# A change to a kernel

A Trainium2 kernel in Tile for eight cores. Each change is traced through the code before it is run; then its result is given, and at the end why.

## The inputs

From the reference program:

~~~python
kernel_name = 'mk_adj_resnorm_d2_adj_r2_9b1f3f'
~~~

The reference program's inputs, by name, type and shape, before any split over the cores:

~~~text
x: bfloat16 [8, 1024, 256]
adj: bfloat16 [1024, 1024]
L0_gnn_W: bfloat16 [256, 256]
L0_gnn_a: bfloat16 [512, 1]
L0_gnn_beta: bfloat16 [1]
L1_gnn_w3_w: bfloat16 [256, 512]
L1_gnn_w3_b: bfloat16 [256]
L1_gnn_u3_w: bfloat16 [256, 256]
L1_gnn_u3_b: bfloat16 [256]
L1_gnn_w4_w: bfloat16 [256, 512]
L1_gnn_w4_b: bfloat16 [256]
L1_gnn_w5_w: bfloat16 [256, 512]
L1_gnn_w5_b: bfloat16 [256]
L1_gnn_u5_w: bfloat16 [256, 256]
L1_gnn_u5_b: bfloat16 [256]
~~~

## The kernel

This version passes the check below.

~~~python
from contextlib import ExitStack
import concourse.bass as bass
import concourse.tile as tile
from concourse import mybir
from concourse.kernels.custom_comms.operand import get_peer_info
from concourse.libnrt import ArmIdentity
from concourse.masks import make_identity
F32 = mybir.dt.float32
BF = mybir.dt.bfloat16
HF = mybir.dt.float16
AF = mybir.ActivationFunctionType
OP = mybir.AluOpType
ET = mybir.EngineType
P = 128
N = 1024
D = 256
T = 8
H = 512
EPS = 1e-5
LAST_CHUNKS = [(0, 256), (256, 256), (512, 256), (768, 256)]
def input_shard_spec():
    return {"x": (("core_a", "core_b", "hbm"), None, None)}
def kernel(tc, ins, outs):
    nc = tc.nc
    x = ins["x"][0]
    adj = ins["adj"]
    out = outs[0]
    groups = [list(range(8))]
    with (
        tc.sbuf_pool(name="const", bufs=1) as cst,
        tc.sbuf_pool(name="state", bufs=1) as st,
        tc.sbuf_pool(name="work", bufs=2) as wk,
        tc.sbuf_pool(name="att", bufs=3) as at,
        tc.sbuf_pool(name="small", bufs=6) as sm,
        tc.psum_pool(name="psb", bufs=2) as psB,
        tc.psum_pool(name="psa", bufs=1) as psA,
        tc.manual_schedule(engines={ET.PE, ET.DVE, ET.Activation, ET.Pool, ET.SP}),
        ExitStack() as stack,
    ):
        x_nat = cst.tile([P, T, D], BF, name="x_nat")
        xr = x.rearrange("(t p) d -> p t d", p=P)
        w_nat = cst.tile([P, 2, D], BF, name="w_nat")
        arow = cst.tile([P, 512], BF, name="arow")
        nc.sync.dma_start(out=w_nat[:], in_=ins["L0_gnn_W"].rearrange("(k p) f -> p k f", p=P))
        nc.sync.dma_start(out=arow[:], in_=ins["L0_gnn_a"].rearrange("f o -> o f").broadcast_to([P, 512]))
        nc.sync.dma_start(out=x_nat[:, 0:4], in_=xr[:, 0:4])
        nc.sync.dma_start(out=x_nat[:, 4:8], in_=xr[:, 4:8])
        adj_nat = [cst.tile([P, N], BF, name=f"adj{t}") for t in range(T)]
        nc.sync.dma_start(out=adj_nat[0][:], in_=adj[0:P, :])
        beta = cst.tile([P, 1], BF, name="beta")
        nc.sync.dma_start(out=beta[:], in_=ins["L0_gnn_beta"].rearrange("(o f) -> o f", o=1).broadcast_to([P, 1]))
        pid = nc.sync.partition_id()
        adj_own = cst.tile([P, N], BF, name="adj_own")
        nc.sync.dma_start(out=adj_own[:], in_=adj[bass.ds(pid * P, P), :])
        wraw = {}
        for nm, w in (("L1_gnn_w4_w", 512), ("L1_gnn_u3_w", 256), ("L1_gnn_w5_w", 512), ("L1_gnn_u5_w", 256), ("L1_gnn_w3_w", 512)):
            wraw[nm] = cst.tile([P, 2, w], BF, name="raw_" + nm)
        def load_adj(*ts):
            for t in ts:
                nc.sync.dma_start(out=adj_nat[t][:], in_=adj[t * P:(t + 1) * P, :])
        def load_w(*nms):
            for nm in nms:
                nc.sync.dma_start(out=wraw[nm][:], in_=ins[nm].rearrange("(o p) i -> p o i", p=P))
        load_adj(1)
        load_w("L1_gnn_w4_w", "L1_gnn_u3_w")
        load_adj(2)
        load_w("L1_gnn_w5_w", "L1_gnn_u5_w", "L1_gnn_w3_w")
        load_adj(3, 4, 5)
        braw = cst.tile([P, 5, 2], BF, name="braw")
        for k, nm in enumerate(("L1_gnn_w3_b", "L1_gnn_u3_b", "L1_gnn_w4_b", "L1_gnn_w5_b", "L1_gnn_u5_b")):
            nc.sync.dma_start(out=braw[:, k, :], in_=ins[nm].rearrange("(o p) -> p o", p=P))
        load_adj(6, 7)
        ident = cst.tile([P, P], BF, name="ident")
        make_identity(nc, ident[:])
        warm = cst.tile([P, H], BF, name="warm")
        nc.vector.memset(warm[:], 0.0)
        nhalf = cst.tile([P, 4], F32, name="nhalf")
        nc.vector.memset(nhalf[:], -0.5)
        nident = cst.tile([P, P], BF, name="nident")
        nc.vector.tensor_scalar(nident[:], ident[:], -1.0, None, OP.mult)
        betaf = cst.tile([P, 1], F32, name="betaf")
        dgb = cst.tile([P, P], BF, name="dgb")
        bias_r = cst.tile([P, 2], F32, name="bias_r")
        bias_z = cst.tile([P, 2], F32, name="bias_z")
        bias_h = cst.tile([P, 2], F32, name="bias_h")
        adjT_own = cst.tile([P, T, P], BF, name="adjT_own")
        adjT = cst.tile([P, T, T, P], BF, name="adjT")
        wT = {k: cst.tile([P, 2, D], BF, name="wT_" + k) for k in ("w4", "u3", "d3", "w5", "u5")}
        xT = cst.tile([P, 2, N], BF, name="xT")
        hext = cst.tile([P, T, D], BF, name="hext")
        s1 = cst.tile([P, T], F32, name="s1")
        s1_02 = cst.tile([P, T], F32, name="s1_02")
        s2b08 = cst.tile([P, N], HF, name="s2b08")
        s2b02 = cst.tile([P, N], HF, name="s2b02")
        hN = [st.tile([P, T, D], BF, name=f"hN{s}") for s in range(3)]
        hT = [st.tile([P, 2, N], BF, name=f"hT{s}") for s in range(3)]
        every = [st.tile([P, 7, w // P, D], BF, name=f"every{i}") for i, (_, w) in enumerate(LAST_CHUNKS)]
        wp = psB.tile([P, H], F32, tag="hp", name="wp")
        for q in range(9):
            nc.tensor.matmul(wp[:], warm[:, 0:P], warm[:], start=True, stop=True)
        wa = cst.tile([P, 2, 2], F32, name="wa")
        wa1 = cst.tile([P, 2], BF, name="wa1")
        wa2b = cst.tile([P, 2, P], BF, name="wa2b")
        for a in (1, 0):
            for k in range(2):
                scr = wk.tile([P, D], F32, name="scr")
                nc.vector.tensor_tensor_reduce(scr[:], w_nat[:, k, :], arow[:, a * D:(a + 1) * D], 1.0, 0.0, OP.mult, OP.add, wa[:, k, a:a + 1])
                if a:
                    nc.vector.tensor_copy(wa2b[:, k, :], wa[:, k, 1:2].broadcast_to([P, P]))
        nc.vector.tensor_copy(wa1[:], wa[:, :, 0])
        for c in range(2):
            px = psB.tile([P, 2, H], BF, tag="tr", name="px")
            for k in range(2):
                for q in range(4):
                    nc.tensor.transpose(px[:, k, q * P:(q + 1) * P], x_nat[:, 4 * c + q, k * P:(k + 1) * P], ident[:])
            nc.vector.tensor_copy(xT[:, 0, c * H:(c + 1) * H], px[:, 0, :])
            nc.scalar.copy(xT[:, 1, c * H:(c + 1) * H], px[:, 1, :])
        ps1 = psA.tile([P, T], F32, tag="acc11", name="ps1")
        for c in range(2):
            cs = slice(c * H, (c + 1) * H)
            p2 = psB.tile([P, H], F32, tag="hp", name="p2")
            for k in range(2):
                nc.tensor.matmul(p2[:], wa2b[:, k, :], xT[:, k, cs], start=k == 0, stop=k == 1)
            nc.vector.tensor_scalar(s2b08[:, cs], p2[:], 0.8, None, OP.mult)
            nc.scalar.mul(s2b02[:, cs], p2[:], 0.2)
            for t in range(4 * c, 4 * c + 4):
                for k in range(2):
                    nc.tensor.matmul(ps1[:, t:t + 1], xT[:, k, t * P:(t + 1) * P], wa1[:, k:k + 1], start=k == 0, stop=k == 1)
        nc.vector.tensor_copy(s1[:], ps1[:])
        nc.vector.tensor_scalar(s1_02[:], ps1[:], 0.2, None, OP.mult)
        def x_times_w(i):
            ph = psA.tile([P, 2, D], F32, tag=f"acc{i % 2}{i // 2 % 2}", name="ph")
            for q in range(2):
                for k in range(2):
                    nc.tensor.matmul(ph[:, q, :], xT[:, k, (2 * i + q) * P:(2 * i + q + 1) * P], w_nat[:, k, :], start=k == 0, stop=k == 1)
            nc.scalar.copy(hext[:, 2 * i:2 * i + 2, :], ph[:])
        x_times_w(0)
        x_times_w(1)
        pt = psB.tile([P, T, P], BF, tag="tr", name="pt")
        for mt in range(T):
            nc.tensor.transpose(pt[:, mt, :], adj_own[:, mt * P:(mt + 1) * P], ident[:])
        nc.scalar.copy(adjT_own[:], pt[:])
        agc = ExitStack()
        cc = agc.enter_context(tc.collective(replica_groups=groups, shared_outs=[adjT[:]], sems=1))
        (ag_sem,) = cc.sems
        ag_inc = cc.remote_dma_broadcast_einops(adjT[:], adjT_own[:], remote_sem=ag_sem, repeat="R p t n -> S p R t n")
        ag_cc = cc
        x_times_w(2)
        spec = {
            "w4": [("L1_gnn_w4_w", 0, 1), ("L1_gnn_w4_w", 1, 1)],
            "u3": [("L1_gnn_u3_w", 0, 1)],
            "w5": [("L1_gnn_w5_w", 0, 1), ("L1_gnn_w5_w", 1, 1)],
            "u5": [("L1_gnn_u5_w", 0, 1)],
            "d3": [("L1_gnn_w3_w", 0, 1), ("L1_gnn_w3_w", 1, 1), ("L1_gnn_w4_w", 0, -1), ("L1_gnn_w4_w", 1, -1)],
        }
        def weights(key, slot):
            pw = psA.tile([P, 2, D], F32, tag=slot, name="pw")
            terms = spec[key]
            for ik in range(2):
                for o in range(2):
                    for q, (nm, half, sg) in enumerate(terms):
                        nc.tensor.matmul(pw[:, ik, o * P:(o + 1) * P], wraw[nm][:, o, half * D + ik * P:half * D + (ik + 1) * P],
                                         ident[:] if sg > 0 else nident[:], start=q == 0, stop=q == len(terms) - 1)
            nc.scalar.copy(wT[key][:], pw[:])
        es, nmxs, pes, dens, rdgs, peTs, hps, ags, rss, nbs, parts = ({} for _ in range(11))
        def leaky(t):
            es[t] = at.tile([P, N], HF, name="lk")
            nc.vector.tensor_scalar(es[t][:], s2b08[:], s1[:, t:t + 1], s1_02[:, t:t + 1], OP.add, OP.max)
        def leaky_add(t):
            nc.vector.tensor_tensor(es[t][:], es[t][:], s2b02[:], OP.add)
        def masked(t):
            e = at.tile([P, N], F32, name="e", bufs=2)
            mx = sm.tile([P, 1], F32, name="mx")
            nc.vector.tensor_tensor_reduce(e[:], es[t][:], adj_nat[t][:], 1.0, -3.0e38, OP.mult, OP.max, mx[:])
            nmx = sm.tile([P, 1], F32, name="nmx")
            nc.gpsimd.tensor_scalar(nmx[:], mx[:], -1.0, None, OP.mult)
            pe = at.tile([P, N], BF, name="pe")
            den = sm.tile([P, 1], F32, name="den")
            nc.scalar.activation(pe[:], e[:], AF.Exp, bias=nmx[:], accum_out=den[:])
            pes[t], dens[t] = pe, den
        def normaliser(t):
            dg = at.tile([P, P], BF, name="dg")
            rden = sm.tile([P, 1], F32, name="rden")
            nc.vector.reciprocal(rden[:], dens[t][:])
            if t >= 3:
                keep_hT(t - 3)
            nc.vector.tensor_scalar(dg[:], ident[:], rden[:], None, OP.mult)
            rdgs[t] = dg
        def turn(t, tail=False):
            peT = at.tile([P, T, P], BF, name="peT")
            for c in range(2):
                ptr = psB.tile([P, 4, P], F32, tag="tr", name="ptr")
                for j in range(4):
                    nc.tensor.matmul(ptr[:, j, :], pes[t][:, (4 * c + j) * P:(4 * c + j + 1) * P], rdgs[t][:], start=True, stop=True)
                if tail and c:
                    nc.vector.tensor_copy(peT[:, 4 * c:4 * c + 4, :], ptr[:])
                else:
                    nc.scalar.copy(peT[:, 4 * c:4 * c + 4, :], ptr[:])
            peTs[t] = peT
        def attend(t):
            hp = psB.tile([P, D], F32, tag="hp", name="hp")
            nc.tensor.matmul(hp[:], dgb[:], hext[:, t, :], start=True, stop=False)
            for j in range(T):
                nc.tensor.matmul(hp[:], peTs[t][:, j, :], hext[:, j, :], start=False, stop=j == T - 1)
            hps[t] = hp
        def elu_parts(t):
            m = at.tile([P, D], BF, name="m")
            nc.scalar.activation(m[:], hps[t][:], AF.Relu, scale=-1.0)
            ex = at.tile([P, D], BF, name="ex")
            nc.scalar.activation(ex[:], m[:], AF.Exp, scale=-1.0)
            parts[t] = (m, ex)
        def elu_sum(t, which):
            hp = hps[t]
            m, ex = parts[t]
            for q in which:
                nc.tensor.matmul(hp[:], ident[:], (x_nat[:, t, :], m[:], ex[:])[q], start=False, stop=q == 2, skip_group_check=True)
        def on_dve(t):
            return t % 2 == 1 or t >= 5
        def stats(t):
            ag = sm.tile([P, 1, 2], F32, name="ag")
            bn = sm.tile([P, 6], F32, name="bn")
            nc.vector.bn_stats(bn[:], hps[t][:])
            nc.vector.bn_aggr(ag[:, 0, :], bn[:])
            rs = rsqrt(nc, sm, ag, nhalf)
            rss[t], nbs[t] = rs, ag
        def norm_dve(t):
            nc.vector.tensor_scalar(hN[0][:, t, :], hps[t][:], nbs[t][:, 0, 0:1], rss[t][:, 0:1], OP.subtract, OP.mult)
        def norm(t):
            if on_dve(t):
                norm_dve(t)
            else:
                nb = sm.tile([P, 1], F32, name="nb")
                nc.gpsimd.tensor_scalar(nb[:], nbs[t][:, 0, 0:1], rss[t][:, 0:1], -1.0, OP.mult, OP.mult)
                nbs[t] = nb
                nc.scalar.activation(hN[0][:, t, :], hps[t][:], AF.Identity, bias=nbs[t][:], scale=rss[t][:, 0:1])
        pht = {}
        def turn_h(t):
            phT = psB.tile([P, 2, P], BF, tag="tr", name="phT")
            for k in range(2):
                nc.tensor.transpose(phT[:, k, :], hN[0][:, t, k * P:(k + 1) * P], ident[:])
            pht[t] = phT
        def keep_hT(t):
            nc.vector.tensor_copy(hT[0][:, :, t * P:(t + 1) * P], pht[t][:])
        acc = []
        def first_adj(t, cs=(0, 1)):
            if not acc:
                acc.extend(new_acc(psA))
            for c in cs:
                for k in range(2):
                    adj_mm(nc, acc, hN[0], adjT, t, k, c)
        leaky(0)
        for t in range(T):
            leaky_add(t)
            if t + 1 < T:
                leaky(t + 1)
            if t >= 2:
                elu_parts(t - 2)
            if t >= 1:
                normaliser(t - 1)
            if t >= 3:
                norm(t - 3)
            if t >= 1:
                turn(t - 1)
            if t >= 2:
                elu_sum(t - 2, (0, 1, 2))
            if t >= 5:
                first_adj(t - 5, (0,))
            masked(t)
            if t == 0:
                x_times_w(3)
                nc.gpsimd.tensor_copy(betaf[:], beta[:])
                nc.gpsimd.tensor_scalar(dgb[:], ident[:], betaf[:], None, OP.mult)
                weights("w4", "acc00")
            if t >= 2:
                stats(t - 2)
            if t == 1:
                weights("u3", "acc10")
                weights("w5", "acc01")
            if t == 2:
                weights("u5", "acc11")
            if t == 3:
                weights("d3", "acc00")
            if t == 4:
                nc.gpsimd.tensor_tensor(bias_z[:], braw[:, 0, :], braw[:, 1, :], OP.add)
                nc.gpsimd.tensor_tensor(bias_r[:], braw[:, 2, :], braw[:, 1, :], OP.add)
                nc.gpsimd.tensor_tensor(bias_h[:], braw[:, 3, :], braw[:, 4, :], OP.add)
                ag_cc.wait_inc(ag_sem, ag_inc, acquire=[adjT[:]])
                agc.close()
            if t >= 1:
                attend(t - 1)
            if t >= 3:
                turn_h(t - 3)
            if t >= 5:
                first_adj(t - 5, (1,))
        elu_parts(6)
        normaliser(7)
        turn(7, True)
        norm_dve(5)
        elu_sum(6, (0, 1, 2))
        turn_h(5)
        first_adj(3)
        attend(7)
        stats(6)
        keep_hT(5)
        first_adj(4, (0,))
        elu_parts(7)
        norm_dve(6)
        elu_sum(7, (0, 1))
        first_adj(4, (1,))
        elu_sum(7, (2,))
        stats(7)
        first_adj(5)
        turn_h(6)
        keep_hT(6)
        first_adj(6, (0,))
        norm_dve(7)
        turn_h(7)
        first_adj(6, (1,))
        first_adj(7)
        for ev in every:
            nc.gpsimd.memset(ev[:], 0.0)
        def new_aT():
            return [[wk.tile([P, H], BF, tag=f"aT{k}{c}", name=f"aT{k}{c}") for c in range(2)] for k in range(2)]
        aT = new_aT()
        evac(nc, aT, acc, 0)
        keep_hT(7)
        evac(nc, aT, acc, 1)
        fs = [slice(f * P, (f + 1) * P) for f in range(2)]
        class Chunk:
            def __init__(self, s, n0, w, a):
                self.s, self.n0, self.w, self.a = s, n0, w, a
                self.ns = slice(n0, n0 + w)
                self.last = s == 2
                if self.last:
                    self.hb = wk.tile([P, 2, w], BF, tag="hb", name="hb")
                    nc.gpsimd.tensor_tensor(self.hb[:], hT[2][:, :, self.ns], hT[0][:, :, self.ns], OP.add)
            def tiles(self, nm):
                w = self.w
                return [psB.tile([P, w], F32, tag=("tr", "hp")[f], name=f"{nm}{f}")[:] for f in range(2)]
            def mm(self, dst, key, src, start, stop, f):
                for k in range(2):
                    nc.tensor.matmul(dst[f], wT[key][:, k, fs[f]], src[k], start=start and k == 0, stop=stop and k == 1, skip_group_check=True)
            def u3(self):
                self.pr = self.tiles("pr")
                self.h = [hT[self.s][:, k, self.ns] for k in range(2)]
                for f in range(2):
                    self.mm(self.pr, "u3", self.h, True, False, f)
            def reset(self):
                w = self.w
                self.r, self.z, self.rh, self.hv, self.zh = (wk.tile([P, 2, w], BF, tag=nm, name=nm) for nm in ("r", "z", "rh", "hv", "zh"))
                for f in range(2):
                    self.mm(self.pr, "w4", self.a, False, True, f)
                    nc.scalar.activation(self.r[:, f, :], self.pr[f], AF.Sigmoid, bias=bias_r[:, f:f + 1])
                    nc.vector.tensor_tensor(self.rh[:, f, :], self.r[:, f, :], self.h[f], OP.mult)
                self.ph = self.tiles("ph")
                for f in range(2):
                    self.mm(self.ph, "w5", self.a, True, False, f)
            def update(self):
                for f in range(2):
                    self.mm(self.pr, "d3", self.a, False, True, f)
                    nc.scalar.activation(self.z[:, f, :], self.pr[f], AF.Sigmoid, bias=bias_z[:, f:f + 1])
                hfull = hT[self.s][:, :, self.ns]
                base = self.hb[:] if self.last else hfull
                nc.vector.tensor_tensor(self.zh[:], self.z[:], hfull, OP.mult)
                nc.vector.tensor_tensor(self.zh[:], base, self.zh[:], OP.subtract)
            def new_h(self):
                if self.last:
                    self.hn = wk.tile([P, 2, self.w], BF, tag="hn", name="hn")[:]
                else:
                    self.hn = hT[self.s + 1][:, :, self.ns]
                for f in range(2):
                    self.mm(self.ph, "u5", [self.rh[:, k, :] for k in range(2)], False, True, f)
                    nc.scalar.activation(self.hv[:, f, :], self.ph[f], AF.Tanh, bias=bias_h[:, f:f + 1])
                    nc.vector.tensor_tensor(self.hv[:, f, :], self.z[:, f, :], self.hv[:, f, :], OP.mult)
                    nc.vector.tensor_tensor(self.hn[:, f, :], self.hv[:, f, :], self.zh[:, f, :], OP.add)
            def back(self, pool, tag):
                nt = self.w // P
                self.pn = pool.tile([P, nt, D], BF, tag=tag, name="pn")
                for k in range(2):
                    for q in range(nt):
                        nc.tensor.transpose(self.pn[:, q, k * P:(k + 1) * P], self.hn[:, k, q * P:(q + 1) * P], ident[:])
                if not self.last:
                    nc.vector.tensor_copy(hN[self.s + 1][:, self.n0 // P:self.n0 // P + nt, :], self.pn[:])
            def finish(self, i):
                nt = self.w // P
                og = wk.tile([P, nt, D], BF, tag="og", name="og")
                ag = sm.tile([P, nt, 2], F32, tag="agl", name="agl")
                rs = rstd(nc, sm, [self.pn[:, q, :] for q in range(nt)], ag, nhalf)
                self.fin = (i, og, ag, rs)
            def send(self):
                i, og, ag, rs = self.fin
                for q in range(self.w // P):
                    nc.vector.tensor_scalar(og[:, q, :], self.pn[:, q, :], ag[:, q, 0:1], rs[:, q:q + 1], OP.subtract, OP.mult)
                gather(tc, nc, cc, i, og, every[i])
                rows = out[:, self.ns, :].rearrange("b (t p) d -> p b t d", p=P)
                nc.sync.dma_start(out=rows[:, 0], in_=og[:])
                for q in range(self.w // P):
                    nc.sync.dma_start(out=rows[:, 1:8, q], in_=every[i][:, :, q])
        for s in range(2):
            c0, c1 = (Chunk(s, c * H, H, [aT[k][c][:] for k in range(2)]) for c in range(2))
            c0.u3()
            c0.reset()
            c0.update()
            c0.new_h()
            c1.u3()
            c1.reset()
            c0.back(psA, "acc10")
            c1.update()
            c1.new_h()
            if s == 0:
                acc = new_acc(psA)
                for t in range(3):
                    for k in range(2):
                        for c in range(2):
                            adj_mm(nc, acc, hN[1], adjT, t, k, c)
                c1.back(psB, "tr")
                for k in range(2):
                    for c in range(2):
                        adj_mm(nc, acc, hN[1], adjT, 3, k, c)
                aT = new_aT()
                for c in range(2):
                    for t in range(4, 8):
                        for k in range(2):
                            adj_mm(nc, acc, hN[1], adjT, t, k, c)
                    evac(nc, aT, acc, c)
        cc = stack.enter_context(tc.collective(replica_groups=groups, shared_outs=[e[:] for e in every], sems=len(LAST_CHUNKS)))
        slots = ["acc00", "acc10", "acc01", "acc11"]
        la, aa, ch = {}, {}, {}
        def last_adj(j, ts):
            n0, w = LAST_CHUNKS[j]
            if j not in la:
                la[j] = psA.tile([P, 2, w], F32, tag=slots[j % 4], name="la")
            for k in range(2):
                for t in ts:
                    nc.tensor.matmul(la[j][:, k, :], hN[2][:, t, k * P:(k + 1) * P], adjT[:, n0 // P:(n0 + w) // P, t, :],
                                     start=t == 0 and k == 0, stop=t == T - 1, skip_group_check=True)
            if T - 1 in ts:
                a = wk.tile([P, 2, w], BF, tag="la", name="lasb")
                nc.scalar.copy(a[:, 0, :], la[j][:, 0, :])
                nc.vector.tensor_copy(a[:, 1, :], la[j][:, 1, :])
                ch[j] = Chunk(2, n0, w, [a[:, k, :] for k in range(2)])
        lo, hi = range(4), range(4, 8)
        last_adj(0, lo)
        last_adj(1, lo)
        c1.back(psB, "tr")
        last_adj(2, lo)
        last_adj(3, lo)
        last_adj(0, hi)
        last_adj(1, hi)
        ch[0].u3()
        ch[0].reset()
        ch[0].update()
        last_adj(2, hi)
        ch[0].new_h()
        ch[1].u3()
        ch[1].reset()
        ch[1].update()
        ch[0].back(psA, slots[0])
        ch[0].finish(0)
        last_adj(3, hi)
        ch[0].send()
        ch[1].new_h()
        ch[2].u3()
        ch[2].reset()
        ch[2].update()
        ch[1].back(psA, slots[1])
        ch[1].finish(1)
        ch[3].u3()
        ch[2].new_h()
        ch[1].send()
        ch[3].reset()
        ch[3].update()
        ch[2].back(psA, slots[2])
        ch[2].finish(2)
        ch[3].new_h()
        ch[2].send()
        ch[3].back(psA, slots[3])
        ch[3].finish(3)
        ch[3].send()
def new_acc(psA):
    return [[psA.tile([P, H], F32, tag=f"acc{k}{c}", name=f"acc{k}{c}") for c in range(2)] for k in range(2)]
def gather(tc, nc, cc, ci, og, ev):
    arms = [ArmIdentity(k, n=128) for k in range(128)]
    at = {a.logical: a for a in arms}
    def route(a):
        return get_peer_info(a.pa, at[a.logical - a.logical % 8].pa)
    for arm in tc.SwitchCoreId([ET.Pool], n=128):
        rank = arm.logical % 8
        if rank:
            to = route(arm)
            cc.remote_dma(ev[:, rank - 1], og[:], remote_sem=cc.sems[ci], pid=to.peer_pid, routing_id=to.peer_routing_id, dma_engine_mask=to.peer_dma_mask)
        else:
            total = sum(bin(route(at[arm.logical + r]).peer_dma_mask).count("1") for r in range(1, 8))
            cc.wait_entry_barrier(synchronizes=[ev[:]])
            cc.wait_inc(cc.sems[ci], total, acquire=[ev[:]])
def adj_mm(nc, acc, hn, adjT, t, k, c):
    nc.tensor.matmul(acc[k][c][:], hn[:, t, k * P:(k + 1) * P], adjT[:, 4 * c:4 * c + 4, t, :], start=t == 0, stop=t == T - 1)
def evac(nc, aT, acc, c):
    nc.scalar.copy(aT[0][c][:], acc[0][c][:])
    nc.vector.tensor_copy(aT[1][c][:], acc[1][c][:])
def rstd(nc, sm, srcs, ag, nhalf):
    n = len(srcs)
    bn = sm.tile([P, n, 6], F32, tag=f"bn{n}", name="bn")
    for q, src in enumerate(srcs):
        nc.vector.bn_stats(bn[:, q, :], src)
        nc.vector.bn_aggr(ag[:, q, :], bn[:, q, :])
    return rsqrt(nc, sm, ag, nhalf)
def rsqrt(nc, sm, ag, nhalf):
    n = ag.shape[1]
    ve = sm.tile([P, n], F32, tag=f"ve{n}", name="ve")
    nc.gpsimd.tensor_scalar(ve[:], ag[:, :, 1], EPS, None, OP.add)
    rs = sm.tile([P, n], F32, tag=f"rs{n}", name="rs")
    nc.gpsimd.tensor_tensor(rs[:], ve[:], nhalf[:, 0:n], OP.pow)
    return rs
~~~

## The check

Each version is built for the chip and then run in the instruction-level simulator with its race detector on. The run must end, and the outputs must be finite and agree with the reference within bounds. A version can fail by a data race, a semaphore race, a deadlock, NaN or inf, wrong values, a read of memory that it has not written, or a refusal by the build. The simulator fills memory that was never written with NaN and refuses most reads of bytes that still belong to an earlier tile. Tile gives a tile its slot at its first write; tiles of one tag take their slots in the order in which the code first writes them, while other ready work may be reordered; a deadlock over slots is found when the kernel is built.

## Change 1, to the kernel above

~~~diff
--- before.py
+++ after.py
@@ -79,6 +79,7 @@
         nident = cst.tile([P, P], BF, name="nident")
         nc.vector.tensor_scalar(nident[:], ident[:], -1.0, None, OP.mult)
         betaf = cst.tile([P, 1], F32, name="betaf")
+        sig = cst.tile([P, 1], F32, name="sig")
         dgb = cst.tile([P, P], BF, name="dgb")
         bias_r = cst.tile([P, 2], F32, name="bias_r")
         bias_z = cst.tile([P, 2], F32, name="bias_z")
@@ -263,8 +264,8 @@
                 turn(t - 1)
             if t >= 2:
                 elu_sum(t - 2, (0, 1, 2))
-            if t >= 5:
-                first_adj(t - 5, (0,))
+            if t >= 4:
+                first_adj(t - 4, (0,))
             masked(t)
             if t == 0:
                 x_times_w(3)
@@ -280,7 +281,7 @@
                 weights("u5", "acc11")
             if t == 3:
                 weights("d3", "acc00")
-            if t == 4:
+            if t == 3:
                 nc.gpsimd.tensor_tensor(bias_z[:], braw[:, 0, :], braw[:, 1, :], OP.add)
                 nc.gpsimd.tensor_tensor(bias_r[:], braw[:, 2, :], braw[:, 1, :], OP.add)
                 nc.gpsimd.tensor_tensor(bias_h[:], braw[:, 3, :], braw[:, 4, :], OP.add)
@@ -290,44 +291,11 @@
                 attend(t - 1)
             if t >= 3:
                 turn_h(t - 3)
-            if t >= 5:
-                first_adj(t - 5, (1,))
-        elu_parts(6)
-        normaliser(7)
-        turn(7, True)
-        norm_dve(5)
-        elu_sum(6, (0, 1, 2))
-        turn_h(5)
-        first_adj(3)
-        attend(7)
-        stats(6)
-        keep_hT(5)
-        first_adj(4, (0,))
-        elu_parts(7)
-        norm_dve(6)
-        elu_sum(7, (0, 1))
-        first_adj(4, (1,))
-        elu_sum(7, (2,))
-        stats(7)
-        first_adj(5)
-        turn_h(6)
-        keep_hT(6)
-        first_adj(6, (0,))
-        norm_dve(7)
-        turn_h(7)
-        first_adj(6, (1,))
-        first_adj(7)
-        for ev in every:
-            nc.gpsimd.memset(ev[:], 0.0)
-        def new_aT():
-            return [[wk.tile([P, H], BF, tag=f"aT{k}{c}", name=f"aT{k}{c}") for c in range(2)] for k in range(2)]
-        aT = new_aT()
-        evac(nc, aT, acc, 0)
-        keep_hT(7)
-        evac(nc, aT, acc, 1)
+            if t >= 4:
+                first_adj(t - 4, (1,))
         fs = [slice(f * P, (f + 1) * P) for f in range(2)]
         class Chunk:
-            def __init__(self, s, n0, w, a):
+            def __init__(self, s, n0, w, a=None):
                 self.s, self.n0, self.w, self.a = s, n0, w, a
                 self.ns = slice(n0, n0 + w)
                 self.last = s == 2
@@ -396,9 +364,45 @@
                 nc.sync.dma_start(out=rows[:, 0], in_=og[:])
                 for q in range(self.w // P):
                     nc.sync.dma_start(out=rows[:, 1:8, q], in_=every[i][:, :, q])
+        elu_parts(6)
+        normaliser(7)
+        norm_dve(5)
+        turn(7, True)
+        elu_sum(6, (0, 1, 2))
+        turn_h(5)
+        first_adj(4, (0,))
+        attend(7)
+        stats(6)
+        keep_hT(5)
+        elu_parts(7)
+        nc.scalar.activation(sig[:], nhalf[:, 0:1], AF.Sigmoid)
+        norm_dve(6)
+        first_adj(4, (1,))
+        first_adj(5)
+        elu_sum(7, (0, 1, 2))
+        turn_h(6)
+        stats(7)
+        keep_hT(6)
+        first_adj(6)
+        c0 = Chunk(0, 0, H)
+        c0.u3()
+        norm_dve(7)
+        turn_h(7)
+        first_adj(7)
+        for ev in every:
+            nc.gpsimd.memset(ev[:], 0.0)
+        def new_aT():
+            return [[wk.tile([P, H], BF, tag=f"aT{k}{c}", name=f"aT{k}{c}") for c in range(2)] for k in range(2)]
+        aT = new_aT()
+        evac(nc, aT, acc, 0)
+        keep_hT(7)
+        evac(nc, aT, acc, 1)
         for s in range(2):
-            c0, c1 = (Chunk(s, c * H, H, [aT[k][c][:] for k in range(2)]) for c in range(2))
-            c0.u3()
+            if s:
+                c0 = Chunk(s, 0, H)
+                c0.u3()
+            c1 = Chunk(s, H, H)
+            c0.a, c1.a = ([aT[k][c][:] for k in range(2)] for c in range(2))
             c0.reset()
             c0.update()
             c0.new_h()
~~~

### Trace

1. Hunks in order.
   - `sig`: new [P,1] F32 const tile.
   - `first_adj(t - 4, (0,))` from t=4: accumulation into acc00..acc11 starts one trip earlier.
   - Bias adds, `ag_cc.wait_inc` and `agc.close()`: from t==4 to t==3.
   - `first_adj(t - 4, (1,))`: same shift. The old tail is removed from this place.
   - `Chunk.__init__` gets `a=None`.
   - The tail is rebuilt after the class. `norm_dve(5)` now precedes `turn(7, True)`, a Sigmoid into `sig` is added, and `c0 = Chunk(0, 0, H); c0.u3()` precedes `norm_dve(7)`, `turn_h(7)` and `first_adj(7)` (psB tags tr and hp, `hT[0]`).
   - Loop over s: c0 is made here only for s=1, and `.a` is assigned afterwards.

2. Does the earlier `first_adj` read `adjT` before the broadcast is acquired? The first call is at t=4. `ag_cc.wait_inc(ag_sem, ag_inc, acquire=[adjT[:]])` now stands at t==3, a whole trip earlier in code. The count `ag_inc` and the semaphore are unchanged, and the sends were issued before `x_times_w(2)`. No peer's send depends on anything after this wait, so waiting sooner forms no cross-core cycle. `agc.close()` still precedes the second `tc.collective`. The engine that carries the wait is not visible, but the acquire orders the PE reads whichever it is.

3. Is `hN[0]` ready? At t=4, `first_adj(0)` reads tile 0, written by `norm(0)` at t=3 from `stats(0)` at t=2. At t=5 it reads tile 1, from `norm(1)` at t=4. At t=7 it reads tile 3, from `norm(3)` at t=6. In the tail, tile 4 comes from `norm(4)` at t=7, and tiles 5, 6 and 7 come from `norm_dve(5)`, `(6)` and `(7)`, each above its `first_adj`. Every read has its writer earlier in code.

4. Is each term added exactly once? The loop gives t=0..3 for both c. The tail gives 4 with c=0, 4 with c=1, then 5, 6, 7. That is eight terms per (k,c), with `start=t == 0` first and `stop=t == T - 1` last. Each of the four accumulators is [P,512] F32, a whole 2 KiB bank, so no other group's start clears its bits.

5. Are the psA slots free at t=4, with bufs=1? `new_acc` runs at the first `first_adj`. The earlier owners inside the loop are `x_times_w(3)` (acc11, t=0), w4 (acc00, t=0), u3 (acc10) and w5 (acc01) at t=1, u5 (acc11, t=2) and d3 (acc00, t=3). All end in `nc.scalar.copy(wT[key][:], pw[:])`, or the hext copy, before t=4. The d3 copy is the closest, one trip ahead on ACT, and it needs only earlier PE work. `braw`, read by the moved bias adds, is loaded by sync DMAs far above.

6. Can the tag "tr" (two slots) deadlock with pr0 inserted? The first-write order is ptr7a, ptr7b, phT5, phT6, pr0, phT7, then ph0 in `c0.reset`.
   - ptr7a replaces the last ptr of `turn(6)`, copied on ACT. ptr7b replaces phT4, freed by `keep_hT(4)` inside `normaliser(7)`.
   - phT5 and phT6 replace ptr7a and ptr7b, both copied inside `turn(7, True)`.
   - pr0 takes phT5's slot, freed by `keep_hT(5)`, above it.
   - phT7 takes phT6's slot, freed by `keep_hT(6)`, above it.
   - ph0 needs a slot while pr0 lives on to d3. phT7's is freed by `keep_hT(7)`, between the evacs and before `c0.reset()`.
   
   Each release stands earlier in code than the write that needs it.

7. Tag "hp": hp6, hp7, pr1, ph1. hp7 takes hp5's slot after `norm_dve(5)`, which precedes `attend(7)`. pr1 is first written while hp7 is still needed by `norm_dve(7)`. It takes hp6's slot, whose last reader `norm_dve(6)` is above. ph1 takes hp7's slot after `norm_dve(7)`. Had u3 stood above `norm_dve(6)`, PE would have faced a full tag; it does not.

8. Can the queues form a ring in the tail? PE: turn(7), elu_sum(6), turn_h(5), adj 4 c0, attend(7), adj 4 c1, adj 5, elu_sum(7), turn_h(6), adj 6, u3, turn_h(7), adj 7. DVE: keep 4 and dg7, norm 5, peT copy, stats 6, keep 5, norm 6, stats 7, keep 6, norm 7, evac, keep 7, evac. ACT: elu_parts 6, peT copy, elu_parts 7, sig, evacs. `stats(7)` waits on elu_sum(7), which waits on elu_parts(7), which waits on attend(7). PE's turn_h(6) waits on norm 6, ahead of stats 7. All edges run from earlier code to later code, so there is no cycle.

9. Does `c0.u3()` read unwritten `hT[0]`? It reads columns 0..511, tiles 0..3. `keep_hT(0)`..`keep_hT(3)` ran through `normaliser(3)`..`normaliser(6)`, at t=4..7. `keep_hT(7)` later writes columns 896..1023, which do not overlap. `wT["u3"]` dates from t=1. The pr banks are opened with `start` at k==0 over all 512 columns. The transposes of phT7 go to the other tr slot, so pr0's written bits survive until w4 and d3 add.

10. Names: `fs`, `Chunk` and `wT` exist before u3, and `new_aT` before use. `self.a` is read only in `reset` and `update`, after `c0.a, c1.a = (...)`. For s=1, c0 is rebuilt and its u3 reads `hT[1]` columns written by `c0.new_h()` at s=0; `aT` was renewed at the end of s=0. c1 calls u3 inside the loop as before. `ch[j]` still passes a list.

11. The Sigmoid activation reads `nhalf[:, 0:1]` (-0.5, memset early) and writes an SBUF F32 tile of the same shape, which is legal on ACT and finite. Nothing reads `sig`. It stands after the last Exp; the Trainium skill's ScalarE page says a copy sits in every table set and tanh is in the sigmoid set, so later work is unaffected. Its space is a few bytes.

12. Weighing: the riskiest new access is u3's early claim of one tr and one hp slot. `keep_hT(5)` and `norm_dve(6)` above it close that, with `keep_hT(7)` ahead of `c0.reset()` for ph0. The earlier `adjT` read is closed by the moved `wait_inc`. No fault was found; the version should pass.

Verdict before the run: it passes the check (chance of passing: 91 in 100).

### Result

The version passed the check.

## Why change 1 passed

A near version failed with a data race:

~~~text
concourse.bass_interp.WorkerRaceCondition: Worker process crashed during simulation: 1 (exit code 1), 2 (exit code 1), 3 (exit code 1), 4 (exit code 1), 5 (exit code 1), 6 (exit code 1), 7 (exit code 1), 8 (exit code 1)
Worker 1 raised bass_rust.RaceCondition: Multi-core race on adjT_180: prior op issued by core 0, current op issued by core 0 (detected on core 0)
READ(adjT_180) without proper synchronization with prior op WRITE(adjT_180) that updates collective_0_88 to 2, but this READ only waited on collective_0_88 >= 0.
[cut]
~~~

From that version to this one:

~~~diff
--- before.py
+++ after.py
@@ -282,5 +282,5 @@
             if t == 3:
                 weights("d3", "acc00")
-            if t == 4:
+            if t == 3:
                 nc.gpsimd.tensor_tensor(bias_z[:], braw[:, 0, :], braw[:, 1, :], OP.add)
                 nc.gpsimd.tensor_tensor(bias_r[:], braw[:, 2, :], braw[:, 1, :], OP.add)
~~~

The tightest place is the first read of `adjT`. The change starts `first_adj(t - 4, (0,))` at t=4, and that call stands above `masked(t)`, before the block that holds `ag_cc.wait_inc(ag_sem, ag_inc, acquire=[adjT[:]])`. With `if t == 3:` the wait is declared one trip ahead, so every `adjT` read follows it in code.

The position matters because a plain `wait_inc` executes nothing and holds no engine. It makes this core's later reads and writes of the acquired buffer wait for the count. The near version kept `if t == 4:`, so its first `adjT` matmuls were traced before the declaration and took no wait. Its message says so: a READ of `adjT_180` "only waited on collective_0_88 >= 0", against a WRITE that updates the semaphore to 2. The message names no instruction, but the only `adjT` reads above that wait in the code are the two matmuls of `first_adj(t - 4, (0,))` at t=4. The deciding rule is the tools' settled behaviour of `wait_inc`; the message confirms it.

The kernel before the change kept the wait at t==4 safely, because its first `first_adj` came at t=5.

The early `c0.u3()` holds too: `keep_hT(5)` frees a `tr` slot and `norm_dve(6)` an `hp` slot above it.

The trace in hindsight. Step 2 decided it, placing the moved wait a trip before the first `adjT` read. Its words "The engine that carries the wait is not visible" are false: this call has no `block_collective=True`, so it carries no engine wait, and later accesses to `adjT` wait for the count. Its conclusion on order and on no cross-core cycle stands. The other counts recheck: eight terms per accumulator in step 4, tiles 0 to 3 kept by t=7 in step 9, and the `tr` and `hp` orders in steps 6 and 7. The pass settles the slot and queue doubts of steps 6 to 8 for the build and simulator; no chip run is shown.

To carry over. When a loop's consumer of a collective's destination is moved to an earlier trip, check that the non-blocking `wait_inc` naming that buffer in `acquire=` still stands above its first read in code order, including reads earlier within the same trip.
